# Edge weights and reciprocal edge sums moved from SBUF into PSUM, with all eight banks allocated as one tensor and the carry matmuls given a new place

A Trainium2 kernel in raw Bass, reviewed for correctness before it was run.

## The reference

~~~python
import numpy as np
import jax
import jax.numpy as jnp
def _softmax(x, axis=-1):
    return jax.nn.softmax(x, axis=axis)
def _gelu(x):
    return jax.nn.gelu(x, approximate=True)
def _silu(x):
    return jax.nn.silu(x)
def _sigmoid(x):
    return jax.nn.sigmoid(x)
def _layernorm(x, axis=-1, eps=1e-05):
    m = jnp.mean(x, axis=axis, keepdims=True)
    v = jnp.var(x, axis=axis, keepdims=True)
    return (x - m) / jnp.sqrt(v + eps)
def _scatter_add(tgt, idx, src, axis=0):
    return tgt.at[idx].add(src)
def _segment_sum(src, seg, n):
    return jax.ops.segment_sum(src, seg, n)
kernel_name = 'mk_gnn_resnorm_d2_gnn_r64_d3580a'
def setup_inputs(seed: int=0):
    np.random.seed(seed)
    _w = jnp.asarray
    def _rec_inputs():
        import jax
        import jax.numpy as jnp
        _gk = jax.random.key(seed)
        x = -0.000202 + 1 * jax.random.normal(jax.random.fold_in(_gk, 1), (50000, 128), jnp.float32)
        src = jax.random.randint(jax.random.fold_in(_gk, 2), (25000,), 0, 50000, jnp.int32)
        dst = jax.random.randint(jax.random.fold_in(_gk, 3), (25000,), 0, 50000, jnp.int32)
        _o = jnp.argsort(dst, stable=True)
        src = src[_o]
        dst = dst[_o]
        edge_attr3_4x1 = jax.random.uniform(jax.random.fold_in(_gk, 12), (25000, 4, 1), jnp.float32, 0.0, 1)
        edge_attr_70 = 0.000111316 + 1.00009 * jax.random.normal(jax.random.fold_in(_gk, 13), (25000, 70), jnp.float32)
        return (x, src, dst, edge_attr3_4x1, edge_attr_70)
    x, src, dst, edge_attr3_4x1, edge_attr_70 = _rec_inputs()
    def _L0_gnn_setup():
        import jax, jax.numpy as jnp
        import numpy as np
        N_NODES = 50000
        IN_C = 128
        OUT_C = 128
        EDGE_F = 65
        N_EDGES = 12500
        EDGE_ATTR_COLS = 70
        key = jax.random.key(seed)
        ks = jax.random.split(key, 10)
        fcat = 3 * IN_C + EDGE_F
        sc = lambda d: 1.0 / np.sqrt(d)
        return {'x': jax.random.normal(ks[0], (N_NODES, IN_C), dtype=jnp.float32), 'edge_index': jax.random.randint(ks[1], (2, N_EDGES), 0, N_NODES, dtype=jnp.int32), 'edge_attr': jax.random.normal(ks[2], (N_EDGES, EDGE_ATTR_COLS), dtype=jnp.float32), 'Wf': jax.random.normal(ks[3], (fcat, IN_C), dtype=jnp.float32) * sc(fcat), 'bf': jnp.zeros((IN_C,), dtype=jnp.float32), 'Wq': jax.random.normal(ks[4], (IN_C, IN_C), dtype=jnp.float32) * sc(IN_C), 'Wk': jax.random.normal(ks[5], (IN_C, IN_C), dtype=jnp.float32) * sc(IN_C), 'Wa': jax.random.normal(ks[6], (IN_C, 1), dtype=jnp.float32) * sc(IN_C), 'Wu': jax.random.normal(ks[7], (IN_C, OUT_C), dtype=jnp.float32) * sc(IN_C), 'bu': jnp.zeros((OUT_C,), dtype=jnp.float32)}
    _L0_gnn_all = _L0_gnn_setup()
    _L0_gnn_in = {k: v for k, v in _L0_gnn_all.items() if k in ('Wf', 'bf', 'Wq', 'Wk', 'Wa', 'Wu', 'bu')}
    del _L0_gnn_all
    def _L1_gnn_setup():
        import jax, jax.numpy as jnp
        import numpy as np
        N_NODES = 50000
        N_EDGES = 12500
        N_HEADS = 4
        FEAT = 128
        key = jax.random.key(seed)
        k1, k2, k3, k4 = jax.random.split(key, 4)
        h = jax.random.normal(k1, (N_NODES, FEAT), dtype=jnp.float32)
        e = jax.random.uniform(k2, (N_EDGES, N_HEADS, 1), dtype=jnp.float32)
        src = jax.random.randint(k3, (N_EDGES,), 0, N_NODES, dtype=jnp.int64)
        dst = jax.random.randint(k4, (N_EDGES,), 0, N_NODES, dtype=jnp.int64)
        return {'h': h, 'e': e, 'src': src, 'dst': dst}
    _L1_gnn_all = _L1_gnn_setup()
    _L1_gnn_in = {k: v for k, v in _L1_gnn_all.items() if k in ()}
    del _L1_gnn_all
    return {'x': x, 'src': src, 'dst': dst, 'edge_attr3_4x1': edge_attr3_4x1, 'edge_attr_70': edge_attr_70, 'L0_gnn_Wf': _L0_gnn_in['Wf'], 'L0_gnn_bf': _L0_gnn_in['bf'], 'L0_gnn_Wq': _L0_gnn_in['Wq'], 'L0_gnn_Wk': _L0_gnn_in['Wk'], 'L0_gnn_Wa': _L0_gnn_in['Wa'], 'L0_gnn_Wu': _L0_gnn_in['Wu'], 'L0_gnn_bu': _L0_gnn_in['bu']}
def reference(x, src, dst, edge_attr3_4x1, edge_attr_70, L0_gnn_Wf, L0_gnn_bf, L0_gnn_Wq, L0_gnn_Wk, L0_gnn_Wa, L0_gnn_Wu, L0_gnn_bu):
    import jax
    import jax.numpy as jnp
    def _L0_gnn_ref(x, edge_index, edge_attr, Wf, bf, Wq, Wk, Wa, Wu, bu):
        import jax, jax.numpy as jnp
        import numpy as np
        N_NODES = 50000
        IN_C = 128
        OUT_C = 128
        EDGE_F = 65
        N_EDGES = 12500
        EDGE_ATTR_COLS = 70
        src = edge_index[0]
        tgt = edge_index[1]
        ni = x[src]
        nj = x[tgt]
        mask = (edge_attr[:, 0:1] < 8).astype(x.dtype)
        fcat = jnp.concatenate([ni, nj, ni - nj, edge_attr[:, :EDGE_F]], axis=1)
        f = jax.nn.elu(fcat @ Wf + bf) * mask
        scale = IN_C ** (-0.5)
        q = ni @ Wq
        k = f @ Wk
        a = jnp.tanh(q * k * scale @ Wa)
        numerator = jnp.exp(a)
        a_sum = jax.ops.segment_sum(a, src, num_segments=N_NODES)
        denominator = jnp.exp(a_sum)[src]
        s = numerator / denominator
        z = s * f
        aggr = jax.ops.segment_sum(z, src, num_segments=N_NODES)
        return (x + aggr) @ Wu + bu
    def _L1_gnn_ref(h, e, src, dst):
        import jax, jax.numpy as jnp
        import numpy as np
        N_NODES = 50000
        N_EDGES = 12500
        N_HEADS = 4
        FEAT = 128
        N = h.shape[0]
        H = e.shape[-2]
        x = h.reshape(N, H, -1)
        src2 = jnp.concatenate([src, dst])
        dst2 = jnp.concatenate([dst, src])
        e2 = jnp.concatenate([e, e], axis=0)
        e_sum = jax.ops.segment_sum(e2, dst2, num_segments=N)
        e2 = e2 / e_sum[dst2]
        gamma = 0.0
        loop = jnp.arange(N, dtype=src.dtype)
        src3 = jnp.concatenate([src2, loop])
        dst3 = jnp.concatenate([dst2, loop])
        e3 = jnp.concatenate([e2, jnp.full((N, H, 1), gamma, dtype=e.dtype)], axis=0)
        e3 = jnp.where((src3 == dst3)[:, None, None], gamma, e3)
        def f(y):
            return jax.ops.segment_sum(y[src3] * e3, dst3, num_segments=N)
        dt = jnp.asarray(1.0, dtype=h.dtype)
        k1 = f(x)
        k2 = f(x + dt * k1 / 3)
        k3 = f(x + dt * (k2 - k1 / 3))
        k4 = f(x + dt * (k1 - k2 + k3))
        y = x + dt * 0.125 * (k1 + 3 * (k2 + k3) + k4)
        return y.reshape(N, -1)
    edge_index = jnp.stack([src, dst])
    x = _layernorm(x + _L0_gnn_ref(x, edge_index, edge_attr_70, L0_gnn_Wf, L0_gnn_bf, L0_gnn_Wq, L0_gnn_Wk, L0_gnn_Wa, L0_gnn_Wu, L0_gnn_bu), axis=-1)
    x = _layernorm(x + _L1_gnn_ref(x, edge_attr3_4x1, src, dst), axis=-1)
    return x
_drawn_inputs = setup_inputs
def setup_inputs(seed=0):
    import zlib
    import numpy as np
    out = dict(_drawn_inputs(seed))
    spreads = {'L0_gnn_bf': (0.0, 0.1), 'L0_gnn_bu': (0.0, 0.1)}
    factors = {'L0_gnn_Wq': 3.77, 'L0_gnn_Wk': 3.805, 'L0_gnn_Wa': 3.708}
    for name, (base, spread) in spreads.items():
        noise = np.random.default_rng([zlib.crc32(name.encode()), seed]).standard_normal(out[name].shape)
        drawn = base * np.exp(spread * noise) if base else spread * noise
        out[name] = jnp.asarray(drawn.astype(out[name].dtype))
    for name, factor in factors.items():
        out[name] = (out[name] * factor).astype(out[name].dtype)
    return out
~~~

## The kernel before

This version passed the check below.

Parts that the change does not touch are left out, as marked.

~~~python
from contextlib import ExitStack
import concourse.bass as bass
from concourse import mybir
F32 = mybir.dt.float32
F16 = mybir.dt.float16
I32 = mybir.dt.int32
ALU = mybir.AluOpType
ACT = mybir.ActivationFunctionType
N = 50000
E = 25000
D = 128
H = 4
HF = D // H
EF = 65
Q = 4
ST = Q * 128
NS = -(-E // ST)
NT = NS * Q
NP = NT * 128
HALF = NT // 2
TAIL = E - (NT - 1) * 128
ZP, ZR = 96, 11
ROWS = NS * ZP * ZR
assert ROWS >= N + ST
AW = D + 4
XW = D + 1
EPS = 1e-5
C = 392
M = 128 * C
XROW = M
ZROW = M + 128
UR = ZROW + 8
B = 8
NB = C // B
SN = 512
SHIFT = 15
BIAS = 256
EP, EC = 125, 200
PAD_CODE = (N + BIAS) << SHIFT
PAD = 2.0 ** ((PAD_CODE >> 23) - 127) * (1 + (PAD_CODE & 0x7FFFFF) / 2.0 ** 23)
HI = 98
HG = 4
NHG = 2 * EC // HG
R = 6
NCH = (N // 128) // R
NMAIN = NCH * R * 128
NREST = N - NMAIN
FLIPS = {k: 2 if k == 9 else 1 for k in range(1, 17)}
def sort_before(k):
    return 1 + sum(FLIPS[i] + 2 * i + (2 if i >= 10 else 0) for i in range(1, k))
def build(nc, x, src, dst, e_in, ea_in, Wf, bf, Wq, Wk, Wa, Wu, bu, out):
    key_rows = nc.dram_tensor("key_rows", (NP,), I32).ap()
    agg = nc.dram_tensor("agg", (ROWS, AW), F32).ap()
    x1 = nc.dram_tensor("x1", (N, XW), F32).ap()
    edge_d = nc.dram_tensor("edge_d", (E, 8), F32).ap()
    sorted_d = nc.dram_tensor("sorted_d", (128 * SN,), F32).ap()
    row_of = nc.dram_tensor("row_of", (HI * 512,), I32).ap()
    u = [nc.dram_tensor(f"u{i}", (UR, D), F32).ap() for i in range(3)]
    total = [nc.dram_tensor(f"total{i}", (UR, D), F32).ap() for i in range(3)]
    with ExitStack() as ctx:
        def sb(name, shape, dt=F32, stage=None):
            return (stage or ctx).enter_context(nc.sbuf_tensor(name, shape, dt))
        def sem(name):
            return ctx.enter_context(nc.semaphore(name))
        bank = [ctx.enter_context(nc.psum_tensor(f"bank{i}", [128, 512], F32)) for i in range(8)]
        ident = sb("ident", [128, 128])
        pos = sb("pos", [128, ST])
        part = sb("part", [128, Q])
        after = sb("after", [128, 128])
        ones = sb("ones", [128, ST])
        first_row = sb("first_row", [128, 128])
        eps_t = sb("eps_t", [128, 1])
        key = sb("key", [128, 2 * NT])
        node_idx = sb("node_idx", [128, 2 * NT], I32)
        spare = sb("spare", [128, Q])
        before = sb("before", [128, Q, ST])
        attr = [sb(f"attr{i}", [128, Q, EF + 1]) for i in range(3)]
        za = [sb(f"za{i}", [128, Q, AW]) for i in range(2)]
        junk = sb("junk", [128, Q, ST])
        keyf = sb("keyf", [128, C])
        edge_id = sb("edge_id", [128, C], I32)
        cont = sb("cont", [128, C])
        in_first = sb("in_first", [128, C])
        is_end = sb("is_end", [128, C])
        first_idx = sb("first_idx", [128, 1], I32)
        chain = sb("chain", [128, 128])
        far_i = sb("far_i", [128, C], I32)
        far_row = sb("far_row", [128, C], I32)
        wt = sb("wt", [128, C, H])
        inv = sb("inv", [128, C, H])
        inv_first = sb("inv_first", [128, H])
        cross_sum = sb("cross_sum", [128, D])
        fin_idx = sb("fin_idx", [128, NCH * R], I32)
        fin_rest = sb("fin_rest", [NREST, 1], I32)
        w_attr = sb("w_attr", [EF + 1, D])
        w_src = sb("w_src", [128, 2, D])
        w_dst = sb("w_dst", [128, D])
        wu = sb("wu", [128, D])
        bu4 = sb("bu4", [128, 4, D])
        held = ctx.enter_context(ExitStack())
        pos_i = sb("pos_i", [128, ST], I32, held)
        part_i = sb("part_i", [128, Q], I32, held)
        zero = sb("zero", [ZP, ZR * AW], F32, held)
        rows_i = sb("rows_i", [HALF, 2, 2, 128], I32, held)
        rows_f = sb("rows_f", [HALF, 4, 128], F32, held)
        ends_i = sb("ends_i", [EP, 2, EC], I32, held)
        id_i = sb("id_i", [128, 2, EC], I32, held)
        edge_t = sb("edge_t", [EP, EC, 8], F32, held)
        ends_f = sb("ends_f", [EP, 2, EC], F32, held)
        srt = [sb(f"srt{i}", [128, SN], F32, held) for i in range(2)]
        srt_i = srt[0][:, :].bitcast(I32)
        sgn = sb("sgn", [128, 8], F32, held)
        bit_i = sb("bit_i", [128, 8], I32, held)
        pos_h = sb("pos_h", [128, ST], F16, held)
        part_of = sb("part_of", [EP, 2, 2 * EC], I32, held)
        part_f = sb("part_f", [EP, 2, 2 * EC], F32, held)
        hot_hi = [sb(f"hot_hi{i}", [EP, HG, HI], F16, held) for i in range(2)]
        hot_lo = [sb(f"hot_lo{i}", [EP, HG, 512], F16, held) for i in range(2)]
        cnt = sb("cnt", [HI, 512], F32, held)
        cum = sb("cum", [HI, 512], F32, held)
        row_sum = sb("row_sum", [HI, 1], F32, held)
        base_sb = sb("base_sb", [HI, 1], F32, held)
        span_f = sb("span_f", [HI, 2, 512], F32, held)
        span_i = sb("span_i", [HI, 2, 512], I32, held)
        span_q = sb("span_q", [HI, 2, 512], F32, held)
        span_r = sb("span_r", [HI, 2, 512], F32, held)
# ... lines 127 to 147 left out
        with nc.Block() as block:
# ... lines 149 to 157 left out
            def _(sp):
# ... lines 159 to 177 left out
                for i in range(4):
                    sp.dma_start(bu4[:, i, :], bu.rearrange("(o n) -> o n", o=1).to_broadcast([128, D])
                                 ).then_inc(w_in, 16)
                sp.wait_ge(edge_zero, 1)
# ... lines 182 to 215 left out
            def _(pe):
                pe.wait_ge(rows_f_set, 1)
                pe.wait_ge(const_set, 2)
                for i in range(4):
                    t = pe.transpose(bank[0][:, i * HALF:(i + 1) * HALF], rows_f[:, i, :], ident[0:HALF, 0:HALF])
                t.then_inc(key_t_done, 1)
                pe.wait_ge(w_in, 176)
                pe.transpose(bank[1][:, 0:128], wqk[:, 0, :], ident[:, :])
                pe.transpose(bank[1][:, 128:256], wqk[:, 1, :], ident[:, :]).then_inc(w_t, 1)
                pe.wait_ge(w_tc, 2)
                pe.matmul(bank[2][:, 0:128], wqk_t[:, 0, :], wqk_t[:, 1, :], start=True, stop=True).then_inc(w_m, 1)
                def turn(of, to, n):
                    pe.wait_ge(srt_set, n)
# ... lines 229 to 232 left out
                for k in range(10, 17):
                    a = sum(i + (2 if i >= 10 else 0) for i in range(1, k)) % 2
                    turn(srt[a], bank[3], sort_before(k) + FLIPS[k])
                    turn(srt[(a + 1 + k - 9) % 2], bank[4], sort_before(k) + FLIPS[k] + 1 + 2 * (k - 9))
                for n in range(NHG):
                    pe.wait_ge(hot_set, n + 1)
                    for i in range(HG):
                        t = pe.matmul(bank[5][0:HI, :], hot_hi[n % 2][:, i, :], hot_lo[n % 2][:, i, :],
                                      start=(n == 0 and i == 0), stop=(n == NHG - 1 and i == HG - 1))
                    t.then_inc(counted, 1)
                pe.wait_ge(cnt_set, 2)
                pe.matmul(bank[6][0:HI, 0:1], after[0:HI, 0:HI], row_sum[:, :], start=True, stop=True
                          ).then_inc(base_done, 1)
                pe.wait_ge(dec_set, 3)
                pe.transpose(bank[7][:, 0:128], key0[:, :], ident[:, :]).then_inc(key0_done, 1)
            @block.vector
            def _(v):
# ... lines 250 to 297 left out
                v.wait_ge(key_t_done, 1)
                v.tensor_copy(key[:, :], bank[0][:, 0:2 * NT]).then_inc(key_set, 1)
                v.wait_ge(w_in, 176)
                v.tensor_tensor(w_src[:, 0, :], w_raw[:, 0, :], w_raw[:, 2, :], ALU.add).then_inc(w_set, 1)
                v.tensor_tensor(w_dst[:, :], w_raw[:, 1, :], w_raw[:, 2, :], ALU.subtract).then_inc(w_set, 1)
                v.wait_ge(w_t, 1)
                v.tensor_copy(wqk_t[:, 0, :], bank[1][:, 0:128]).then_inc(w_tc, 1)
                v.tensor_scalar(wqk_t[:, 1, :], bank[1][:, 128:256], wa[:, 0:1], float(D) ** -0.5,
                                ALU.mult, ALU.mult).then_inc(w_tc, 1)
                v.wait_ge(key_set, 1)
                v.scalar_tensor_tensor(node_idx[:, :], key[:, :], float(N), key[:, :], ALU.is_lt, ALU.mult
                                       ).then_inc(key_set, 1)
                v.wait_ge(w_m, 1)
                v.tensor_copy(w_src[:, 1, :], bank[2][:, 0:128]).then_inc(w_set, 1)
                n, turned, a = 1, 0, 0
                def compare(a, s, n):
# ... lines 314 to 319 left out
                for k in range(1, 17):
# ... lines 321 to 338 left out
                    if k >= 10:
                        turned += 1
                        v.wait_ge(srt_turned, turned)
                        a = 1 - a
                        v.tensor_copy(srt[a][:, :], bank[3][:, :]).then_inc(srt_set, 1)
                        n += 1
                        for j in range(k - 1, 8, -1):
# ... lines 346 to 349 left out
                        a = 1 - a
                        v.tensor_copy(srt[a][:, :], bank[4][:, :]).then_inc(srt_set, 1)
                        n += 1
                    for j in range(min(k - 1, 8), -1, -1):
# ... lines 354 to 366 left out
                v.wait_ge(counted, NHG)
                v.tensor_copy(cnt[:, :], bank[5][0:HI, :]).then_inc(cnt_set, 1)
                v.wait_ge(cnt_set, 1)
                v.tensor_reduce(row_sum[:, :], cnt[:, :], mybir.AxisListType.X, ALU.add).then_inc(cnt_set, 1)
                v.wait_ge(base_done, 1)
                v.tensor_copy(base_sb[:, :], bank[6][0:HI, 0:1]).then_inc(cnt_set, 1)
                v.wait_ge(cnt_set, 3)
                v.tensor_tensor_scan(cum[:, :], ones[0:HI, :], cnt[:, :], base_sb[:, 0:1], ALU.mult, ALU.add
# ... lines 375 to 423 left out
                v.wait_ge(key0_done, 1)
                v.scalar_tensor_tensor(chain[:, :], bank[7][:, 0:128], keyf[:, C - 1:C], after[:, :],
                                       ALU.is_equal, ALU.mult).then_inc(dec_set, 1)
                v.wait_ge(dec_set, 6)
# ... lines 428 to 451 left out
        (turned, turned_sb, mm_done, same_set, mask_set, neg_set, ex_set, act_set, logit_set, att_set,
         exp_set, z_ready, r_done, half_copied, r_copied, att_put, n_earlier, sc_set, sc_done) = (
             sem("a_" + n) for n in (
                 "turned", "turned_sb", "mm_done", "same_set", "mask_set", "neg_set", "ex_set", "act_set",
                 "logit_set", "att_set", "exp_set", "z_ready", "r_done", "half_copied", "r_copied", "att_put",
                 "n_earlier", "sc_set", "sc_done"))
        t_src, t_dst, t_attr, b_h, b_t = bank[0], bank[1], bank[2], bank[3], bank[4]
        r_bank = [bank[5], bank[6]]
        with nc.Block() as block:
            @block.sync
            def _(sp):
                for s in range(NS):
# ... lines 464 to 480 left out
                    sp.dma_start(key_row[par][:, :], key_rows[s * ST:(s + 1) * ST]
                                 .rearrange("(o n) -> o n", o=1).to_broadcast([128, ST])).then_inc(row_in[par], 16)
            @block.gpsimd
            def _(g):
# ... lines 485 to 510 left out
            def _(pe):
# ... lines 512 to 522 left out
                for s in range(NS):
# ... lines 524 to 535 left out
                    for j in range(Q):
                        c = slice(j * 128, (j + 1) * 128)
                        pe.matmul(b_h[:, c], xs_t[:, c], w_src[:, 0, :], start=True, stop=False)
                        pe.matmul(b_h[:, c], xd_t[:, c], w_dst[:, :], start=False, stop=False)
                        pe.matmul(b_h[:, c], attr_t[:, c], w_attr[:, :], start=False, stop=True)
                        t = pe.matmul(b_t[:, c], xs_t[:, c], w_src[:, 1, :], start=True, stop=True)
                    t.then_inc(mm_done, 1)
                    if s >= 1:
# ... lines 544 to 573 left out
            def _(v):
                for s in range(NS):
# ... lines 576 to 619 left out
                    v.tensor_tensor(za[par][:, :, 0:D], act_f[:, :].rearrange("p (j f) -> p j f", j=Q),
                                    exp_att[:, :].unsqueeze(2).to_broadcast([128, Q, D]), ALU.mult
                                    ).then_inc(z_ready, 1)
        held.close()
        edge_s = sb("edge_s", [128, C, 8], F32, held)
        far = sb("far", [128, C], F32, held)
        differ = sb("differ", [128, C], F32, held)
        e_sum = sb("e_sum", [128, H, C], F32, held)
        e_last = sb("e_last", [128, H], F32, held)
        e_carry = sb("e_carry", [128, H], F32, held)
        xc = [sb(f"xc{i}", [128, R * XW], F32, held) for i in range(4)]
        ag = [sb(f"ag{i}", [128, R, AW], F32, held) for i in range(4)]
# ... lines 632 to 641 left out
        def shape(s):
            return (NREST, 1) if s == NCH else (128, R)
        def chunk(a, s, w):
            if s == NCH:
                return a[NMAIN:N, 0:w].rearrange("(p r) f -> p r f", r=1)
            v = a[0:NMAIN, 0:w].rearrange("(p c r) f -> p c r f", p=128, r=R)[:, s, :, :]
# ... lines 648 to 651 left out
        def moments(v, s, sems):
            P, RR = shape(s)
# ... lines 654 to 662 left out
        def root(act, s, sems):
            P, RR = shape(s)
# ... lines 665 to 670 left out
        def shifts(v, s, sems):
            P, RR = shape(s)
# ... lines 673 to 676 left out
        def scale(act, s, sems, rows=None):
            P, RR = shape(s)
# ... lines 679 to 687 left out
            else:
                at = fin_rest[:, :] if s == NCH else rows[:, s * R:s * R + R]
                act.copy(normed[s % 2][0:P, 0:RR, D].bitcast(I32), at).then_inc(normed_set, 1)
        def put(sp, s, sems, to, w=D):
            P, RR = shape(s)
# ... lines 693 to 700 left out
        edge_in = sem("n_edge_in")
        wt_set, last_done = sem("n_wt_set"), sem("n_last_done")
        n_sems = norm_sems("n_")
        n_res, n_normed, n_written = n_sems[0], n_sems[6], n_sems[7]
        def halves(s):
            return 1 if s == NCH else 2
        with nc.Block() as block:
            @block.sync
            def _(sp):
                for s in range(NCH + 1):
                    P, RR = shape(s)
                    if s >= 4:
                        sp.wait_ge(n_res, s - 3)
                    sp.dma_start(xcv(s % 4, P, RR, D), chunk(x, s, D)).then_inc(chunk_in[s % 4], 16)
                    sp.dma_start(ag[s % 4][0:P, 0:RR, :], chunk(agg, s, AW)).then_inc(chunk_in[s % 4], 16)
                    if s >= 4:
                        put(sp, s - 4, n_sems, x1, XW)
                for s in range(NCH - 3, NCH + 1):
                    put(sp, s, n_sems, x1, XW)
                for i in range(2):
                    sp.wait_ge(n_written[i], (NCH + 2 - i) // 2 * 16)
            @block.gpsimd
            def _(g):
                for c in range(C):
                    g.indirect_dma_start(edge_s[:, c, :], None, edge_d[:, :], bass.IndirectOffsetOnAxis(
                        ap=edge_id[:, c:c + 1], axis=0)).then_inc(edge_in, 16)
                g.wait_ge(edge_in, C * 16)
            @block.scalar
            def _(act):
                act.preload_act_table_set("natural_log_exp_and_others")
                for s in range(NCH + 4):
                    if s <= NCH:
                        P, RR = shape(s)
                        act.wait_ge(chunk_in[s % 4], s // 4 * 32 + 32)
                        act.activation(decay[0:P, s % 4, 0:RR], ag[s % 4][0:P, 0:RR, D], ACT.Exp, scale=-1.0
                                       ).then_inc(decay_set, 1)
                    if 2 <= s <= NCH + 2:
                        root(act, s - 2, n_sems)
                    if s >= 3:
                        scale(act, s - 3, n_sems, fin_idx)
                    if s <= NCH:
                        act.wait_ge(xa_turned, s + 1)
                        if s >= 1:
                            act.wait_ge(node_mm, s)
                        b = 4 * (s % 2)
                        for h in range(halves(s)):
                            c = min(RR - 4 * h, 4) * 128
                            act.copy(xa_t[:, h * 512:h * 512 + c], bank[b + h][:, 0:c]).then_inc(xa_t_set, 1)
            @block.tensor
            def _(pe):
                for s in range(NCH + 1):
                    P, RR = shape(s)
                    b = 4 * (s % 2)
                    pe.wait_ge(xa_set, s + 1)
                    for r in range(RR):
                        t = pe.transpose(bank[b + r // 4][:, r % 4 * 128:r % 4 * 128 + P], xa[0:P, r, :],
                                         ident[0:P, 0:P])
                    t.then_inc(xa_turned, 1)
                    if s >= 2:
                        pe.wait_ge(n_res, s - 1)
                    for h in range(halves(s)):
                        c = min(RR - 4 * h, 4)
                        pe.matmul(bank[b + 2 + h][0:P, 0:c * 128], first_row[:, 0:P],
                                  bu4[:, 0:c, :].rearrange("p r f -> p (r f)"), start=True, stop=False)
                    pe.wait_ge(xa_t_set, s * 2 + halves(s))
                    for r in range(RR):
                        o = bank[b + 2 + r // 4][0:P, r % 4 * 128:r % 4 * 128 + 128]
                        t = pe.matmul(o, xa_t[:, r * 128:r * 128 + P], wu[:, :], start=False,
                                      stop=(r % 4 == 3 or r == RR - 1))
                    t.then_inc(node_mm, 1)
                pe.wait_ge(wt_set, 10)
                pe.matmul(bank[0][:, 0:H], chain[:, :], e_last[:, :], start=True, stop=True).then_inc(last_done, 1)
            @block.vector
            def _(v):
                def make_xa(s):
                    P, RR = shape(s)
                    v.wait_ge(decay_set, s + 1)
                    if s >= 1:
                        v.wait_ge(xa_turned, s)
                    for r in range(RR):
                        t = v.scalar_tensor_tensor(xa[0:P, r, :], ag[s % 4][0:P, r, 0:D],
                                                   decay[0:P, s % 4, r:r + 1], xcv(s % 4, P, RR, D)[:, r, :],
                                                   ALU.mult, ALU.add)
                    t.then_inc(xa_set, 1)
                def make_res(s):
                    P, RR = shape(s)
                    b = 4 * (s % 2)
                    v.wait_ge(node_mm, s + 1)
                    if s >= 4:
                        v.wait_ge(n_normed, s - 3)
                    for h in range(halves(s)):
                        c = min(RR - 4 * h, 4)
                        t = v.tensor_tensor(res[s % 4][0:P, 4 * h:4 * h + c, :],
                                            xcv(s % 4, P, RR, D)[:, 4 * h:4 * h + c, :],
                                            bank[b + 2 + h][0:P, 0:c * 128].rearrange("p (r f) -> p r f", f=128),
                                            ALU.add)
                    t.then_inc(n_res, 1)
                    moments(v, s, n_sems)
                for s in range(NCH + 3):
                    if s <= NCH:
                        make_xa(s)
                    if s >= 2:
                        shifts(v, s - 2, n_sems)
                    if 1 <= s <= NCH + 1:
                        make_res(s - 1)
                v.wait_ge(edge_in, C * 16)
                v.tensor_tensor(far[:, :], edge_s[:, :, 0], keyf[:, :], ALU.subtract).then_inc(wt_set, 1)
                for h in range(H):
                    v.tensor_tensor_scan(e_sum[:, h, :], cont[:, :], edge_s[:, :, 1 + h], 0.0, ALU.mult, ALU.add
                                         ).then_inc(wt_set, 1)
                v.wait_ge(wt_set, 5)
                for h in range(H):
                    v.tensor_copy(e_last[:, h:h + 1], e_sum[:, h, C - 1:C]).then_inc(wt_set, 1)
                v.tensor_tensor(differ[:, :], far[:, :], keyf[:, :], ALU.not_equal).then_inc(wt_set, 1)
                v.tensor_scalar(far_i[:, :], far[:, :], 0.0, None, ALU.max).then_inc(wt_set, 1)
                v.wait_ge(wt_set, 11)
                v.tensor_tensor(wt[:, :, :], edge_s[:, :, 1:1 + H], differ[:, :].unsqueeze(2).to_broadcast([128, C, H]),
                                ALU.mult).then_inc(wt_set, 1)
                v.wait_ge(last_done, 1)
                v.tensor_copy(e_carry[:, :], bank[0][:, 0:H]).then_inc(wt_set, 1)
                v.wait_ge(wt_set, 13)
                for h in range(H):
                    v.scalar_tensor_tensor(e_sum[:, h, :], in_first[:, :], e_carry[:, h:h + 1], e_sum[:, h, :],
                                           ALU.mult, ALU.add).then_inc(wt_set, 1)
                v.wait_ge(wt_set, 17)
                v.scalar_tensor_tensor(inv[:, :, :].rearrange("p c h -> p h c"), e_sum[:, :, :], 0.0, e_sum[:, :, :],
                                       ALU.is_equal, ALU.add).then_inc(wt_set, 1)
                v.wait_ge(wt_set, 18)
                v.reciprocal(inv[:, :, :], inv[:, :, :]).then_inc(wt_set, 1)
                v.wait_ge(wt_set, 19)
                for h in range(H):
                    v.tensor_tensor_reduce(junk[:, h, 0:C], inv[:, :, h], is_end[:, :], 1.0, 0.0, ALU.mult, ALU.add,
                                           inv_first[:, h:h + 1]).then_inc(wt_set, 1)
                v.wait_ge(wt_set, 23)
        held.close()
        gx = [sb(f"gx{i}", [128, B * XW], F32, held) for i in range(4)]
        zt = [sb(f"zt{i}", [128, B, D], F32, held) for i in range(2)]
        us = [sb(f"us{i}", [128, B, D], F32, held) for i in range(3)]
        tp = [sb(f"tp{i}", [128, B, D], F32, held) for i in range(3)]
        tn = [sb(f"tn{i}", [128, B, D], F32, held) for i in range(3)]
        first_u = sb("first_u", [128, D], F32, held)
        cross = sb("cross", [128, D], F32, held)
        g_in = [sem(f"h_g_in{i}") for i in range(4)]
        t_in = [sem(f"h_t_in{i}") for i in range(3)]
        u_out = [sem(f"h_u_out{i}") for i in range(3)]
        t_out = [sem(f"h_t_out{i}") for i in range(3)]
        (z_set, run_set, us_set, tn_set, row_kept, first_in, carried, x_set, x_out) = (sem("h_" + n) for n in (
            "z_set", "run_set", "us_set", "tn_set", "row_kept", "first_in", "carried", "x_set", "x_out"))
        def hop(h):
            source = x1 if h == 0 else u[h - 1]
            idx = far_i if h == 0 else far_row
            width = XW if h == 0 else D
            share = (1.0, 0.5, 1.0 / 6, 1.0 / 24)[h]
            so_far = (None, u[0], total[0], total[1])[h]
            target = total[h - 1] if h else None
            done = h * NB
            run0, x0 = h * C, h * 3
            t0 = (h - 1) * NB
            def slot(b, m, n):
                return n * ((NB - 1 - b % m) // m + 1) + b // m
            def rows(t, b):
                return t[0:M, :].rearrange("(p c) f -> p c f", c=C)[:, b * B:(b + 1) * B, :]
            def outs(i, n):
                return slot(i, 3, n + 1) * 16
            def by_head(t):
                return t[:, :, :].rearrange("p j (h f) -> p (j h) f", h=H)
            def per_head(w, cs):
                return w[:, cs, :].rearrange("p j h -> p (j h)").unsqueeze(2).to_broadcast([128, B * H, HF])
            def gxv(i):
                return gx[i][:, 0:B * width].rearrange("p (j f) -> p j f", j=B)
            with nc.Block() as block:
                @block.sync
                def _(sp):
                    for b in range(NB + 1):
                        if h and b < NB:
                            if b >= 3:
                                sp.wait_ge(tn_set, t0 + b - 2)
# ... lines 878 to 886 left out
                    sp.wait_ge(x_set, x0 + 3)
                    if h < 3:
                        sp.dma_start(u[h][XROW:XROW + 128, :], cross[:, :]).then_inc(x_out, 16)
                        for i in range(3):
                            sp.wait_ge(u_out[i], outs(i, h))
                    else:
                        sp.dma_start(target[XROW:XROW + 128, :], cross[:, :]).then_inc(x_out, 16)
                    if h:
                        for i in range(3):
                            sp.wait_ge(t_out[i], outs(i, h - 1))
                    sp.wait_ge(x_out, h * 16 + 16)
                @block.gpsimd
                def _(g):
                    for b in range(NB):
                        if b >= 4:
                            g.wait_ge(z_set, done + b - 3)
                            if h == 0:
                                g.wait_ge(row_kept, b - 3)
                        for j in range(B):
                            c = b * B + j
                            g.indirect_dma_start(gx[b % 4][:, j * width:(j + 1) * width], None, source[:, :],
                                                 bass.IndirectOffsetOnAxis(ap=idx[:, c:c + 1], axis=0)
                                                 ).then_inc(g_in[b % 4], 16)
                    for i in range(3):
                        if h < 3:
                            g.wait_ge(u_out[i], outs(i, h))
                        else:
                            g.wait_ge(t_out[i], outs(i, 2))
                    table = u[h] if h < 3 else target
                    g.indirect_dma_start(first_u[:, :], None, table[0:M, :],
                                         bass.IndirectOffsetOnAxis(ap=first_idx[:, 0:1], axis=0)
                                         ).then_inc(first_in, 16)
                    g.wait_ge(first_in, h * 16 + 16)
                @block.tensor
                def _(pe):
                    pe.wait_ge(run_set, run0 + C - 1)
                    pe.matmul(bank[0][:, 0:D], chain[:, :], zt[(NB - 1) % 2][:, B - 1, :], start=True, stop=True
                              ).then_inc(carried, 1)
                @block.scalar
                def _(act):
                    if h == 0:
                        for b in range(NB):
                            act.wait_ge(g_in[b % 4], (slot(b, 4, h) + 1) * B * 16)
                            act.copy(far_row[:, b * B:(b + 1) * B], gxv(b % 4)[:, :, D].bitcast(I32)
                                     ).then_inc(row_kept, 1)
                @block.vector
                def _(v):
                    for b in range(NB):
                        cs = slice(b * B, (b + 1) * B)
                        z = zt[b % 2]
                        v.wait_ge(g_in[b % 4], (slot(b, 4, h) + 1) * B * 16)
                        if h == 0:
                            for i in range(H):
                                f = slice(i * HF, (i + 1) * HF)
                                t = v.scalar_tensor_tensor(z[:, :, f], gxv(b % 4)[:, :, f], 1.0,
                                                           wt[:, cs, i].unsqueeze(2).to_broadcast([128, B, HF]),
                                                           ALU.mult, ALU.mult)
                            t.then_inc(z_set, 1)
                        else:
                            v.scalar_tensor_tensor(by_head(z), by_head(gxv(b % 4)), 1.0, per_head(wt, cs),
                                                   ALU.mult, ALU.mult).then_inc(z_set, 1)
                        v.wait_ge(z_set, done + b + 1)
                        for j in range(B):
                            c = b * B + j
                            if c == 0:
                                continue
                            prev = z[:, j - 1, :] if j else zt[1 - b % 2][:, B - 1, :]
                            if c >= 2:
                                v.wait_ge(run_set, run0 + c - 1)
                            v.scalar_tensor_tensor(z[:, j, :], prev, cont[:, c:c + 1], z[:, j, :], ALU.mult, ALU.add
                                                   ).then_inc(run_set, 1)
                        v.wait_ge(run_set, run0 + b * B + B - 1)
                        if h < 3 and b >= 3:
                            v.wait_ge(u_out[b % 3], slot(b, 3, h) * 16)
                        v.scalar_tensor_tensor(by_head(us[b % 3]), by_head(z), 1.0, per_head(inv, cs),
                                               ALU.mult, ALU.mult).then_inc(us_set, 1)
                        if h:
                            v.wait_ge(t_in[b % 3], slot(b, 3, h - 1) * 16 + 16)
                            if b >= 3:
                                v.wait_ge(t_out[b % 3], slot(b, 3, h - 1) * 16)
                            v.wait_ge(us_set, done + b + 1)
                            v.scalar_tensor_tensor(tn[b % 3][:, :, :], us[b % 3][:, :, :], share, tp[b % 3][:, :, :],
                                                   ALU.mult, ALU.add).then_inc(tn_set, 1)
                    v.wait_ge(carried, h + 1)
                    v.tensor_tensor(cross[:, :].rearrange("p (h f) -> p h f", h=H),
                                    bank[0][:, 0:D].rearrange("p (h f) -> p h f", h=H),
                                    inv_first[:, :].unsqueeze(2).to_broadcast([128, H, HF]), ALU.mult
                                    ).then_inc(x_set, 1)
                    v.wait_ge(x_set, x0 + 1)
                    v.scalar_tensor_tensor(cross_sum[:, :], cross[:, :], share, cross_sum[:, :], ALU.mult, ALU.add
                                           ).then_inc(run_set, 1)
                    v.wait_ge(first_in, h * 16 + 16)
                    v.wait_ge(run_set, run0 + C)
                    if h < 3:
                        v.tensor_tensor(cross[:, :], cross[:, :], first_u[:, :], ALU.add).then_inc(x_set, 2)
                    else:
                        v.tensor_tensor(cross[:, :], cross_sum[:, :], first_u[:, :], ALU.add).then_inc(x_set, 2)
        for h in range(4):
            hop(h)
        held.close()
        xc = [sb(f"o_xc{i}", [128, R * XW], F32, held) for i in range(4)]
        ag = [sb(f"o_ag{i}", [128, R, AW], F32, held) for i in range(4)]
        res = [sb(f"o_res{i}", [128, R, D], F32, held) for i in range(4)]
        normed = [sb(f"o_normed{i}", [128, R, D], F32, held) for i in range(2)]
        stats = sb("o_stats", [128, R, 6], F32, held)
        mv = [sb(f"o_mv{i}", [128, R, 2], F32, held) for i in range(4)]
        log_v = [sb(f"o_log_v{i}", [128, R], F32, held) for i in range(2)]
        rstd = [sb(f"o_rstd{i}", [128, R], F32, held) for i in range(4)]
        shift = [sb(f"o_shift{i}", [128, R], F32, held) for i in range(4)]
        o_in = [sem(f"o_in{i}") for i in range(4)]
        o_row = [sem(f"o_row{i}") for i in range(4)]
        o_sems = norm_sems("o_")
        o_res, o_normed, o_written = o_sems[0], o_sems[6], o_sems[7]
        with nc.Block() as block:
            @block.sync
            def _(sp):
                for s in range(NCH + 1):
                    P, RR = shape(s)
                    if s >= 4:
                        sp.wait_ge(o_res, s - 3)
                    sp.dma_start(xcv(s % 4, P, RR, XW), chunk(x1, s, XW)).then_inc(o_in[s % 4], 16)
                    if s >= 4:
                        put(sp, s - 4, o_sems, out)
                for s in range(NCH - 3, NCH + 1):
                    put(sp, s, o_sems, out)
                for i in range(2):
                    sp.wait_ge(o_written[i], (NCH + 2 - i) // 2 * 16)
            @block.gpsimd
            def _(g):
                for s in range(NCH + 1):
                    P, RR = shape(s)
                    if s >= 4:
                        g.wait_ge(o_res, s - 3)
                    for r in range(RR):
                        at = fin_rest[:, :] if s == NCH else fin_idx[:, s * R + r:s * R + r + 1]
                        g.indirect_dma_start(ag[s % 4][0:P, r, 0:D], None, total[2][:, :],
                                             bass.IndirectOffsetOnAxis(ap=at, axis=0)).then_inc(o_row[s % 4], 16)
            @block.scalar
            def _(act):
                for s in range(NCH + 2):
                    if s <= NCH:
                        root(act, s, o_sems)
                    if s >= 1:
                        scale(act, s - 1, o_sems)
            @block.vector
            def _(v):
                for s in range(NCH + 2):
                    if s <= NCH:
                        P, RR = shape(s)
# ... lines 1036 to 1044 left out
_INS = ['x', 'src', 'dst', 'edge_attr3_4x1', 'edge_attr_70', 'L0_gnn_Wf', 'L0_gnn_bf', 'L0_gnn_Wq', 'L0_gnn_Wk',
        'L0_gnn_Wa', 'L0_gnn_Wu', 'L0_gnn_bu']
def kernel(**inputs):
# ... lines 1048 to 1053 left out
    for name in _INS:
        a = _np.ascontiguousarray(inputs[name])
        arrays[f"in_{name}_dram"] = a
        args.append(nc.dram_tensor(f"in_{name}_dram", a.shape, _mybir.dt.from_np(a.dtype), kind="ExternalInput").ap())
    args.append(nc.dram_tensor("out_0_dram", (N, D), _mybir.dt.float32, kind="ExternalOutput").ap())
# ... lines 1059 to 1062 left out
~~~

## The change

The change frees about 12.5 KB of SBUF per partition by keeping `wt` and `inv`, 1568 fp32 columns each, in PSUM for the four hops. One PSUM tensor of 4096 columns replaces the eight bank tensors: `bank[i]` becomes a slice, `wt` starts at column 0, and `inv` starts at column 2048. The cross-partition carry matmul moves to the last 128 columns of bank 7, beyond the end of `inv`. A wait on `n_res` keeps the first write of `wt` behind the node phase, and the zero guard now runs in place on `e_sum`, so the reciprocal is the only instruction that writes `inv`.

~~~diff
--- before.py
+++ after.py
@@ -61,9 +61,10 @@
         def sb(name, shape, dt=F32, stage=None):
             return (stage or ctx).enter_context(nc.sbuf_tensor(name, shape, dt))
         def sem(name):
             return ctx.enter_context(nc.semaphore(name))
-        bank = [ctx.enter_context(nc.psum_tensor(f"bank{i}", [128, 512], F32)) for i in range(8)]
+        psum = ctx.enter_context(nc.psum_tensor("psum", [128, 4096], F32))
+        bank = [psum[:, i * 512:(i + 1) * 512] for i in range(8)]
         ident = sb("ident", [128, 128])
         pos = sb("pos", [128, ST])
         part = sb("part", [128, Q])
         after = sb("after", [128, 128])
@@ -85,10 +86,11 @@
         first_idx = sb("first_idx", [128, 1], I32)
         chain = sb("chain", [128, 128])
         far_i = sb("far_i", [128, C], I32)
         far_row = sb("far_row", [128, C], I32)
-        wt = sb("wt", [128, C, H])
-        inv = sb("inv", [128, C, H])
+        wt = psum[:, 0:C * H].rearrange("p (c h) -> p c h", h=H)
+        inv = psum[:, 2048:2048 + C * H].rearrange("p (c h) -> p c h", h=H)
+        carry = bank[7][:, 384:384 + D]
         inv_first = sb("inv_first", [128, H])
         cross_sum = sb("cross_sum", [128, D])
         fin_idx = sb("fin_idx", [128, NCH * R], I32)
         fin_rest = sb("fin_rest", [NREST, 1], I32)
@@ -768,9 +770,9 @@
                         t = pe.matmul(o, xa_t[:, r * 128:r * 128 + P], wu[:, :], start=False,
                                       stop=(r % 4 == 3 or r == RR - 1))
                     t.then_inc(node_mm, 1)
                 pe.wait_ge(wt_set, 10)
-                pe.matmul(bank[0][:, 0:H], chain[:, :], e_last[:, :], start=True, stop=True).then_inc(last_done, 1)
+                pe.matmul(carry[:, 0:H], chain[:, :], e_last[:, :], start=True, stop=True).then_inc(last_done, 1)
             @block.vector
             def _(v):
                 def make_xa(s):
                     P, RR = shape(s)
@@ -813,21 +815,22 @@
                     v.tensor_copy(e_last[:, h:h + 1], e_sum[:, h, C - 1:C]).then_inc(wt_set, 1)
                 v.tensor_tensor(differ[:, :], far[:, :], keyf[:, :], ALU.not_equal).then_inc(wt_set, 1)
                 v.tensor_scalar(far_i[:, :], far[:, :], 0.0, None, ALU.max).then_inc(wt_set, 1)
                 v.wait_ge(wt_set, 11)
-                v.tensor_tensor(wt[:, :, :], edge_s[:, :, 1:1 + H], differ[:, :].unsqueeze(2).to_broadcast([128, C, H]),
+                v.wait_ge(n_res, NCH + 1)
+                v.tensor_tensor(wt, edge_s[:, :, 1:1 + H], differ[:, :].unsqueeze(2).to_broadcast([128, C, H]),
                                 ALU.mult).then_inc(wt_set, 1)
                 v.wait_ge(last_done, 1)
-                v.tensor_copy(e_carry[:, :], bank[0][:, 0:H]).then_inc(wt_set, 1)
+                v.tensor_copy(e_carry[:, :], carry[:, 0:H]).then_inc(wt_set, 1)
                 v.wait_ge(wt_set, 13)
                 for h in range(H):
                     v.scalar_tensor_tensor(e_sum[:, h, :], in_first[:, :], e_carry[:, h:h + 1], e_sum[:, h, :],
                                            ALU.mult, ALU.add).then_inc(wt_set, 1)
                 v.wait_ge(wt_set, 17)
-                v.scalar_tensor_tensor(inv[:, :, :].rearrange("p c h -> p h c"), e_sum[:, :, :], 0.0, e_sum[:, :, :],
+                v.scalar_tensor_tensor(e_sum[:, :, :], e_sum[:, :, :], 0.0, e_sum[:, :, :],
                                        ALU.is_equal, ALU.add).then_inc(wt_set, 1)
                 v.wait_ge(wt_set, 18)
-                v.reciprocal(inv[:, :, :], inv[:, :, :]).then_inc(wt_set, 1)
+                v.reciprocal(inv.rearrange("p c h -> p h c"), e_sum[:, :, :]).then_inc(wt_set, 1)
                 v.wait_ge(wt_set, 19)
                 for h in range(H):
                     v.tensor_tensor_reduce(junk[:, h, 0:C], inv[:, :, h], is_end[:, :], 1.0, 0.0, ALU.mult, ALU.add,
                                            inv_first[:, h:h + 1]).then_inc(wt_set, 1)
@@ -919,9 +922,9 @@
                     g.wait_ge(first_in, h * 16 + 16)
                 @block.tensor
                 def _(pe):
                     pe.wait_ge(run_set, run0 + C - 1)
-                    pe.matmul(bank[0][:, 0:D], chain[:, :], zt[(NB - 1) % 2][:, B - 1, :], start=True, stop=True
+                    pe.matmul(carry, chain[:, :], zt[(NB - 1) % 2][:, B - 1, :], start=True, stop=True
                               ).then_inc(carried, 1)
                 @block.scalar
                 def _(act):
                     if h == 0:
@@ -968,9 +971,9 @@
                             v.scalar_tensor_tensor(tn[b % 3][:, :, :], us[b % 3][:, :, :], share, tp[b % 3][:, :, :],
                                                    ALU.mult, ALU.add).then_inc(tn_set, 1)
                     v.wait_ge(carried, h + 1)
                     v.tensor_tensor(cross[:, :].rearrange("p (h f) -> p h f", h=H),
-                                    bank[0][:, 0:D].rearrange("p (h f) -> p h f", h=H),
+                                    carry.rearrange("p (h f) -> p h f", h=H),
                                     inv_first[:, :].unsqueeze(2).to_broadcast([128, H, HF]), ALU.mult
                                     ).then_inc(x_set, 1)
                     v.wait_ge(x_set, x0 + 1)
                     v.scalar_tensor_tensor(cross_sum[:, :], cross[:, :], share, cross_sum[:, :], ALU.mult, ALU.add
~~~

## The check

The check is the build for the chip, then a run in the instruction-level simulator with its race detector on. The run must end, and the outputs must be finite and agree with the reference within bounds. The ways it can end:

A. it passes
B. a data race: two accesses to the same memory (SBUF, PSUM or DRAM) that nothing orders, a PSUM bank conflict among them
C. a semaphore race: a wait that different increments can meet, or an increment or clear that is not ordered with a wait and can change what the wait sees
D. deadlock or hang: instructions wait on each other for ever, whether the build finds the cycle, the simulator stops, or the run times out
E. NaN or inf turns up in an output or on the way
F. wrong values: finite, but they differ from the reference by more than the check allows
G. a read of memory that was never written or still holds another tile's data, or an access out of bounds
H. the build refuses the kernel: no space, an operand or instruction that the hardware rules do not allow, or a check of the builder such as low-precision accumulation
I. the chip stops the program with an error

## The review, before the run

**Layout.** `C * H` is 1568. `wt` covers columns 0 to 1567: banks 0 to 2 and columns 0 to 31 of bank 3. `inv` covers 2048 to 3615: banks 4 to 6 and columns 0 to 31 of bank 7. `carry` covers 3968 to 4095: columns 384 to 511 of bank 7. No addresses overlap, but `inv` and `carry` share bank 7.

**The hop's carry matmul against the last `inv` read (least trusted).**
- The tensor engine does `pe.wait_ge(run_set, run0 + C - 1)`, which is `run0 + 391`, then writes `carry` in bank 7.
- On the vector engine at `b = 48`, `v.wait_ge(run_set, run0 + b * B + B - 1)` is also `run0 + 391`. The next compute instruction multiplies `by_head(z)` by `per_head(inv, cs)`.
- There `cs` is 384 to 391, so it reads PSUM columns 2048 + 1536 = 3584 to 3615, exactly the part of `inv` in bank 7.
- The same increment releases both. The vector side waits for `carried` only after this multiply, and the tensor side never waits for `us_set`.
- For `h < 3` the multiply also waits on `u_out`, which adds no order against the matmul.
- The multiply covers 1024 elements per partition, about a microsecond, so the two very likely overlap in time. This recurs in all four hops.
- Both touch all 128 partitions. The Trainium skill's PSUM page says a matmul write and a VectorE access to one bank and quadrant collide even at disjoint columns, and must be ordered by bank.
- In the old code `inv` was in SBUF and the matmul had bank 0 to itself, so the early release was harmless.

**Node phase, first write of `wt`.** The new `v.wait_ge(n_res, NCH + 1)` needs 66. `make_res` increments once for each of s = 0 to 65, so it can be met. The last `make_res` waited for `node_mm` 66, and PE reached that only after ACT's PSUM copies, through `xa_t_set`. Banks 0 to 3 are quiet.

**Node phase, carry matmul.** It writes bank 7 after `wt_set` 10. Bank 7 was last read by `make_res(63)`, and PE waited for `n_res` 64 at s = 65. Meanwhile the vector engine writes `wt` in banks 0 to 3. Safe.

**First write of `inv`.** The reciprocal follows `v.wait_ge(last_done, 1)`, so the bank 7 matmul is finished. Safe.

**Counts.** `wt_set` still has one increment per instruction: 12 after `wt`, 13 after `e_carry`, 17, 18, 19, 23. `run_set` gains 391 + 1 = 392 per hop, matching `run0`. No hang or semaphore race appears.

**Read of `carry`.** `cross` waits for `carried` `h + 1`, and the next hop's matmul lies in another Block. Safe.

**Operand rules.** Each changed vector instruction has at most one PSUM tensor input: `wt` with `gx`, `inv` with `z` or `is_end`, `carry` with `inv_first`. PSUM outputs are fp32. No GPSIMD instruction or DMA in the shown code touches `wt` or `inv`. Each matmul output stays within one bank. The `wt` write, the reciprocal and the reductions cross banks. The skill's advanced-details page supports multi-bank reads; writes are a small build doubt.

**Written bits.** `start=True` on `carry` clears the bits of bank 7, not its data, so the tail of `inv` survives between hops.

**Numerics.** The zero guard is elementwise in place on `e_sum`, and the reciprocal reads it only after `wt_set` 18. `wt` and `inv` are fully written before use. Values match the old version.

Everything closes except bank 7 at the end of each hop, where nothing orders the matmul with the multiply.

A 0.17, B 0.70, C 0.01, D 0.01, E 0.01, F 0.02, G 0.01, H 0.06, I 0.01

Forecast: B

## The result

The version failed with a data race.

~~~text
PsumBankConflict: PSUM bank conflict (core 0): DVE READ(psum) and the earlier PE WRITE(psum) both use PSUM bank 7, partitions 0-31, and nothing orders them: the earlier instruction is PE instruction #3536 and engine DVE is only synchronized with PE instructions through #3535. Two engines may not access one 2048-byte PSUM bank within the same 32-partition quadrant at the same time, reads included and whether or not their bytes overlap (here partitions 0-127 on PE and 0-127 on DVE): the bank is one single-ported RAM per partition and the hardware does not arbitrate. On trn2 the NEFF runs to completion and NRT reports TRAINIUM_NC_ERROR_TYPE_PSUM_COLLISION (NRT_EXEC_COMPLETED_WITH_ERR, code 1004), a colliding read can return corrupted data and a colliding Activation or DVE write is mostly dropped; measured for every pairing of a PE write, an Activation read or write and a DVE read or write in one block, clean across quadrants and across banks. Order the two with a semaphore wait, or put them on different banks. (neuron-cc's scheduler fences such pairs, in a pass concourse does not run; Tile serializes the accesses to each PSUM bank.)
Prior Instruction I-16743 :  PE Matmult wait:S[h_run_set]>=391 out=[dt.float32@psum_set+3968:[[4096, 128], [1, 128]]] in=[dt.float32@zt0_set+896:[[1024, 128], [1, 128]], dt.float32@chain_set:[[128, 128], [1, 128]]] start_tensor_calc=True stop_tensor_calc=True tile_size=(128, 128) tile_position=(0, 0)  update:S[h_carried]++1
Current Instruction I-18064 : DVE TensorScalarPtr wait:S[h_u_out0]>=256 out=[dt.float32@us0_set:[[1024, 128], [1, 1024]]] in=[dt.float32@zt0_set:[[1024, 128], [1, 1024]], 1, dt.float32@psum_set+3584:[[4096, 128], [1, 32], [0, 32]]] op0=AluOpType.mult reverse0=False op1=AluOpType.mult reverse1=False apply_transpose=False is_tensor_scalar_addr=False is_scalar_tensor_tensor=True is_tensor_tensor_scan=False negate_second_output=False  update:S[h_us_set]++1
~~~

## The repair

A later version passed the same check. Against the failing version:

~~~diff
--- before.py
+++ after.py
@@ -83,19 +83,19 @@
         cont = sb("cont", [128, C])
         in_first = sb("in_first", [128, C])
         is_end = sb("is_end", [128, C])
         first_idx = sb("first_idx", [128, 1], I32)
         chain = sb("chain", [128, 128])
         far_i = sb("far_i", [128, C], I32)
         far_row = sb("far_row", [128, C], I32)
         wt = psum[:, 0:C * H].rearrange("p (c h) -> p c h", h=H)
         inv = psum[:, 2048:2048 + C * H].rearrange("p (c h) -> p c h", h=H)
-        carry = bank[7][:, 384:384 + D]
+        carry = bank[3][:, 384:384 + D]
         inv_first = sb("inv_first", [128, H])
         cross_sum = sb("cross_sum", [128, D])
         fin_idx = sb("fin_idx", [128, NCH * R], I32)
         fin_rest = sb("fin_rest", [NREST, 1], I32)
         w_attr = sb("w_attr", [EF + 1, D])
         w_src = sb("w_src", [128, 2, D])
         w_dst = sb("w_dst", [128, D])
         wu = sb("wu", [128, D])
         bu4 = sb("bu4", [128, 4, D])
@@ -765,19 +765,19 @@
                         pe.matmul(bank[b + 2 + h][0:P, 0:c * 128], first_row[:, 0:P],
                                   bu4[:, 0:c, :].rearrange("p r f -> p (r f)"), start=True, stop=False)
                     pe.wait_ge(xa_t_set, s * 2 + halves(s))
                     for r in range(RR):
                         o = bank[b + 2 + r // 4][0:P, r % 4 * 128:r % 4 * 128 + 128]
                         t = pe.matmul(o, xa_t[:, r * 128:r * 128 + P], wu[:, :], start=False,
                                       stop=(r % 4 == 3 or r == RR - 1))
                     t.then_inc(node_mm, 1)
                 pe.wait_ge(wt_set, 10)
-                pe.matmul(carry[:, 0:H], chain[:, :], e_last[:, :], start=True, stop=True).then_inc(last_done, 1)
+                pe.matmul(bank[7][:, 0:H], chain[:, :], e_last[:, :], start=True, stop=True).then_inc(last_done, 1)
             @block.vector
             def _(v):
                 def make_xa(s):
                     P, RR = shape(s)
                     v.wait_ge(decay_set, s + 1)
                     if s >= 1:
                         v.wait_ge(xa_turned, s)
                     for r in range(RR):
                         t = v.scalar_tensor_tensor(xa[0:P, r, :], ag[s % 4][0:P, r, 0:D],
@@ -814,19 +814,19 @@
                 for h in range(H):
                     v.tensor_copy(e_last[:, h:h + 1], e_sum[:, h, C - 1:C]).then_inc(wt_set, 1)
                 v.tensor_tensor(differ[:, :], far[:, :], keyf[:, :], ALU.not_equal).then_inc(wt_set, 1)
                 v.tensor_scalar(far_i[:, :], far[:, :], 0.0, None, ALU.max).then_inc(wt_set, 1)
                 v.wait_ge(wt_set, 11)
                 v.wait_ge(n_res, NCH + 1)
                 v.tensor_tensor(wt, edge_s[:, :, 1:1 + H], differ[:, :].unsqueeze(2).to_broadcast([128, C, H]),
                                 ALU.mult).then_inc(wt_set, 1)
                 v.wait_ge(last_done, 1)
-                v.tensor_copy(e_carry[:, :], carry[:, 0:H]).then_inc(wt_set, 1)
+                v.tensor_copy(e_carry[:, :], bank[7][:, 0:H]).then_inc(wt_set, 1)
                 v.wait_ge(wt_set, 13)
                 for h in range(H):
                     v.scalar_tensor_tensor(e_sum[:, h, :], in_first[:, :], e_carry[:, h:h + 1], e_sum[:, h, :],
                                            ALU.mult, ALU.add).then_inc(wt_set, 1)
                 v.wait_ge(wt_set, 17)
                 v.scalar_tensor_tensor(e_sum[:, :, :], e_sum[:, :, :], 0.0, e_sum[:, :, :],
                                        ALU.is_equal, ALU.add).then_inc(wt_set, 1)
                 v.wait_ge(wt_set, 18)
                 v.reciprocal(inv.rearrange("p c h -> p h c"), e_sum[:, :, :]).then_inc(wt_set, 1)
~~~

## Which parts matter

Each of these was run through the same check:

- only the part of the repair at lines 92 to 92 (from `carry = bank[7][:, 384:384 + D]`) of the failing version: failed with a data race ("PsumBankConflict: PSUM bank conflict (core 0): DVE WRITE(psum) and the earlier PE WRITE(psum) both use PSUM bank 3, partitions 0-31, and nothing orders them: the earlier instruction is PE instruction #3535 and engine DVE is only synchronized with PE instructions through #3534. Two engines may not access one 2048-byte PSUM bank within the same 32-partition quadrant at the same time, reads included and whether or not their bytes overlap (here partitions 0-127 on PE and 0-127 on DVE): the bank is one single-ported RAM per partition and the hardware does not")
- only the part of the repair at lines 774 to 774 (from `pe.matmul(carry[:, 0:H], chain[:, :], e_last[:, :], start=True, stop=T`) of the failing version: read memory that it had not written, or went out of bounds ("RuntimeError: Attempt to read data for psum tensor psum (id: 1) accessed memory that's uninitialized")
- only the part of the repair at lines 823 to 823 (from `v.tensor_copy(e_carry[:, :], carry[:, 0:H]).then_inc(wt_set, 1)`) of the failing version: failed with a data race, as before
- the repair without its part at lines 92 to 92 (from `carry = bank[7][:, 384:384 + D]`) of the failing version: failed with a data race, as before
- the repair without its part at lines 774 to 774 (from `pe.matmul(carry[:, 0:H], chain[:, :], e_last[:, :], start=True, stop=T`) of the failing version: failed with a data race ("PsumBankConflict: PSUM bank conflict (core 0): DVE WRITE(psum) and the earlier PE WRITE(psum) both use PSUM bank 3, partitions 0-31, and nothing orders them: the earlier instruction is PE instruction #3535 and engine DVE is only synchronized with PE instructions through #3534. Two engines may not access one 2048-byte PSUM bank within the same 32-partition quadrant at the same time, reads included and whether or not their bytes overlap (here partitions 0-127 on PE and 0-127 on DVE): the bank is one single-ported RAM per partition and the hardware does not")
- the repair without its part at lines 823 to 823 (from `v.tensor_copy(e_carry[:, :], carry[:, 0:H]).then_inc(wt_set, 1)`) of the failing version: gave wrong values ("output 0 (50000, 128): relative error 5.799e-02 (under 2e-2 is asked for); farthest at (30536, 12): 2.817699432373047 for -3.3730714321136475")

## Why

**The fault.** In each hop, the carry matmul and the last multiply by `inv` are released by the same increment, and both use PSUM bank 7.

- `carry = bank[7][:, 384:384 + D]` starts at column 7 × 512 + 384 = 3968, the matmul output address in the message.
- `inv = psum[:, 2048:2048 + C * H]` ends at column 3615. Its last 32 columns, 3584 to 3615, lie at the start of bank 7.
- Those 32 columns hold `c` = 384 to 391, which is `cs` for `b = 48`: 2048 + 384 × 4 = 3584, the DVE input address in the message.

The tensor engine waits `pe.wait_ge(run_set, run0 + C - 1)` and then writes `carry`. The vector engine at `b = 48` waits `v.wait_ge(run_set, run0 + b * B + B - 1)`, also `run0 + 391`, and then multiplies by `per_head(inv, cs)`. The only other wait between the two is on `u_out`, and that one is there for `h < 3` alone. The vector engine waits for `carried` only later, and the tensor engine never waits for `us_set`.

The message shows the first hop. `h_run_set` is 391, so `run0` is 0, and `h_u_out0 >= 256` is `slot(48, 3, 0) * 16` = 16 × 16. The bytes are disjoint, but the rule is per bank and 32-partition quadrant. By the same code every hop has this pair.

**What the repair does.** Moving `carry` to `bank[3]` puts the matmul on a bank that `inv` does not use. Bank 3 holds columns 1536 to 1567 of `wt`, again `c` = 384 to 391. The last read of those happens when `z` is made at `b = 48`. `v.wait_ge(z_set, done + b + 1)` follows it, and only then come the eight `run_set` increments that lead to 391. So that read is ordered before the matmul. The conflict is cured, not hidden.

The other two lines do not touch the hop. The repair without the `carry` line still fails as before. They are needed because of the move.

- The node-phase matmul, if it followed `carry` to bank 3, would meet the write of `wt`, which comes before `v.wait_ge(last_done, 1)`. The run of the `carry` line alone and the run without the matmul line both report that conflict, a DVE write against a PE write in bank 3. `bank[7][:, 0:H]` avoids it. `inv` later overwrites those columns, but only after the copy to `e_carry`, through `wt_set`.
- The copy to `e_carry` must read where the matmul wrote. Without its line the copy reads bank 3, columns 384 to 387. These hold finite leftovers (the earlier `b_h` matmuls fill all 512 columns), so the result is wrong values, relative error 5.799e-02.
- With only the matmul line changed, the copy reads bank 7 from column 384. The visible code had not written there: the node phase fills columns 0 to 255 of that bank. The run stopped on uninitialised PSUM.

An alternative would keep `carry` in bank 7 and add `pe.wait_ge(us_set, done + NB)` before the hop's matmul. It makes PE wait for the last `inv` multiply, since `us_set` gains 49 per hop. Not run.

**Not settled.** How long the two accesses overlap in time is not shown. The conflict in the later hops is not shown by a message either: the one message printed is for the first hop.

## On a chip

Yes, if the two overlap in time: the PSUM page of the Trainium skill gives measurements on trn2 of a TensorE write against a VectorE read in one bank and quadrant, even at disjoint columns, raising `PSUM_COLLISION`, ending with status 1004 and letting the read return wrong data. Here that could spoil the last `us` block of a hop, though no chip run of this kernel is shown.

## The review in hindsight

The review was right. The deciding step was to work out that `inv` does not end at a bank boundary but spills 32 columns into bank 7, and that those columns are exactly `cs` at `b = 48`. It then set the two waits side by side: "The same increment releases both." The addresses 3584 and 3968 and the count 391 all appear in the tool's message.

The review also closed the node-phase matmul in bank 7 by naming `n_res` 64 and the wait on `last_done`. The failing run got past that place. The runs with that matmul in bank 3 show that the choice of bank there matters.

One estimate was looser than the rest: "so the two very likely overlap in time" takes the `u_out` wait before the multiply (present for `h < 3`) as already met, which nothing shown establishes. The forecast did not depend on it.

## What to carry to other kernels

When data that lived in SBUF moves into PSUM, list every bank it touches, from its first column to its last, and treat any other engine's use of those banks that no wait orders as a conflict even if the columns are disjoint. A wait that sufficed while the operand was in SBUF may release two engines at once onto one bank, so check each reader and writer of the moved data against each matmul, and any other engine's access, in its banks. When a scratch region is then moved to another bank, repeat the check for every phase that uses it, and move its readers along with its writers.
